# A change to a kernel

A Trainium2 kernel in raw Bass. Each change is traced through the code before it is run; then its result is given, and at the end why.

## The inputs

From the reference program:

~~~python
kernel_name = 'mk_decoder_preln_d1_seqx_r4_38d478'
~~~

The reference program's inputs, by name, type and shape:

~~~text
x: float32 [4, 512, 512]
ctx_1024: float32 [4, 512, 256]
L0_attn_W_DKV_w: float32 [128, 512]
L0_attn_W_DKV_b: float32 [128]
L0_attn_W_UK_w: float32 [2048, 128]
L0_attn_W_UK_b: float32 [2048]
L0_attn_W_UV_w: float32 [2048, 128]
L0_attn_W_UV_b: float32 [2048]
L0_attn_W_KR_w: float32 [64, 128]
L0_attn_W_KR_b: float32 [64]
L0_attn_W_DQ_w: float32 [384, 512]
L0_attn_W_DQ_b: float32 [384]
L0_attn_W_UQ_w: float32 [2048, 384]
L0_attn_W_UQ_b: float32 [2048]
L0_attn_W_QR_w: float32 [64, 128]
L0_attn_W_QR_b: float32 [64]
L0_attn_W_O_w: float32 [512, 2048]
L0_attn_W_O_b: float32 [512]
L0_xattn_Wq: float32 [128, 256]
L0_xattn_bq: float32 [128]
L0_xattn_Wk: float32 [128, 256]
L0_xattn_bk: float32 [128]
L0_ffn_router_w: float32 [8, 512]
L0_ffn_wg: float32 [8, 512, 352]
L0_ffn_wu: float32 [8, 512, 352]
L0_ffn_wd: float32 [8, 352, 512]
L0_ffn_sg: float32 [512, 704]
L0_ffn_su: float32 [512, 704]
L0_ffn_sd: float32 [704, 512]
~~~

## The kernel

This version passes the check below. Parts that the changes do not touch are left out, as marked.

~~~python
from contextlib import ExitStack
import concourse.bass as bass
from concourse import mybir
from concourse.alu_op_type import AluOpType as ALU
ACT = mybir.ActivationFunctionType
AX = mybir.AxisListType
F32 = mybir.dt.float32
F32R = mybir.dt.float32r
U32 = mybir.dt.uint32
I32 = mybir.dt.int32
P = 128
B, S, D = 4, 512, 512
QT = S // P
TT = B * QT
KD = D // P
# ... lines 16 to 20 left out
E, EH, NSH = 8, 352, 2
NE = E + NSH
KH = 3
HW = [128, 128, EH - 256]
EW = KD * 2 * EH + KH * D
LEAST = 2
SLOT_TILES = 2 * TT + E * LEAST
# ... lines 28 to 37 left out
def decoder_kernel(nc, x, proj_w, proj_b, heads_w, uq_b, uv_b, o_b, ctx_t, qk_w, qk_b,
                   router_w, gate_up_w, down_w, out):
    xv = x.rearrange("(t p) d -> p t d", p=P)
    ov = out.rearrange("(t p) d -> p t d", p=P)
    sorted_dram = nc.dram_tensor("sorted_rows", [(LAPS - 1) * FILL * P, D], F32, kind="Internal").ap()
    routed_dram = sorted_dram
    with ExitStack() as life:
        def sb(name, shape, dt=F32, stack=life):
            return stack.enter_context(nc.sbuf_tensor(name, shape, dt))
        def sem(name):
            return life.enter_context(nc.semaphore(name))
        resid = sb("resid", [P, TT, D])
        ident = sb("ident", [P, P])
        zero_rows = sb("zero_rows", [P, D])
        stats = sb("stats", [P, 2, QT, 6])
        moments = sb("moments", [P, 2, QT, 2])
# ... lines 54 to 61 stand in the diff
        latents = ExitStack()
        ckvT = sb("ckvT", [P, 2, B * S], F32R, latents)
        ckv = sb("ckv", [P, B, 2, QT, KVC], F32R, latents)
        n_sb = sb("n_sb", [P, 2, 2, 2, D], F32R, latents)
        cqT = sb("cqT", [P, 2, KQ, B * S], F32R, latents)
        pack = sb("pack", [P, PACK], F32, latents)
        m_sb = sb("m_sb", [P, 2, 2, QC], F32R, latents)
        qb_now = sb("qb_now", [P, 2], F32, latents)
        uqb = sb("uqb", [P, H], F32, latents)
        uvb = sb("uvb", [P, H], F32, latents)
        ob_cols = sb("ob_cols", [P, KD], F32, latents)
        ob_wide = pack[:, 0:KD * P]
        ob_row = pack[:, KD * P:KD * P + D]
        early = ExitStack()
        projw_raw = sb("projw_raw", [P, KD, D], F32, early)
        projw = sb("projw", [P, 2, KD, D], F32R, early)
        projb = sb("projb", [P, 1 + KQ], F32, early)
        xnT1 = sb("xnT1", [P, 2, 2, KD, S], F32R, early)
        xn1 = sb("xn1", [P, QT, D], F32, early)
        early.close()
        mid = ExitStack()
        qT = sb("qT", [P, 2, 2, S], F32R, mid)
        probs = sb("probs", [P, QT, S], F32, mid)
        pT = sb("pT", [P, 2, 2, QT, S], F32R, mid)
        mixT = sb("mixT", [P, 2, 2, 2, S], F32R, mid)
        mid.close()
# ... lines 88 to 94 stand in the diff
        qkw_raw = sb("qkw_raw", [P, KC, 2 * P], F32, late)
        qkw = sb("qkw", [P, 2, KC, 2 * P], F32R, late)
        qkb = sb("qkb", [P, 2], F32, late)
        qk3 = sb("qk3", [P, 2, 2, S], F32R, late)
        probs3 = sb("probs3", [P, QT, S], F32, late)
        pT3 = sb("pT3", [P, 2, 2, QT, S], F32R, late)
        xnT3 = sb("xnT3", [P, 2, 2, KD, S], F32R, late)
# ... lines 102 to 122 stand in the diff
        col16 = sb("col16", [P, TT], F32, last)
        col16b = sb("col16b", [P, TT], F32, last)
        tiles_of = sb("tiles_of", [P, E], F32, last)
        ends_a = sb("ends_a", [P, E], F32, last)
        ends_b = sb("ends_b", [P, E], F32, last)
        first_f = sb("first_f", [P, E + 1], F32, last)
        first_i = sb("first_i", [P, E + 1], I32, last)
        base = sb("base", [P, E], F32, last)
        choice_gate = sb("choice_gate", [P, 2, TT], F32, last)
        choice_slot = sb("choice_slot", [P, 2, TT], F32, last)
        choice_row = sb("choice_row", [P, 2, TT], U32, last)
        last.close()
        bank = [life.enter_context(nc.psum_tensor(f"bank{i}", [P, D], F32)) for i in range(8)]
        def trio(stage):
            return sem(f"{stage}_product"), sem(f"{stage}_high"), sem(f"{stage}_split")
        projw_loaded = sem("projw_loaded")
        bias_loaded = sem("bias_loaded")
        x_loaded = [sem(f"x_loaded{b}") for b in range(B)]
        ident_zero = sem("ident_zero")
        ident_ready = sem("ident_ready")
        var_ready = sem("var_ready")
        rstd_ready = sem("rstd_ready")
        vec_step = sem("vec_step")
        pack_loaded = sem("pack_loaded")
        fold_product, fold_high, fold_split = trio("fold")
        projw_high = sem("projw_high")
# ... lines 149 to 167 left out
        mixw_loaded = sem("mixw_loaded")
        ctx_loaded = [sem("ctx_loaded0"), sem("ctx_loaded1")]
        mixw_high = sem("mixw_high")
        ctx_high = sem("ctx_high")
        ctx_split = sem("ctx_split")
        norm3_ready = sem("norm3_ready")
        mix_product, mix_high, mix_split = trio("mix")
        scores3_ready = sem("scores3_ready")
        negmax3_ready = sem("negmax3_ready")
        exp3_done = sem("exp3_done")
        rowinv3_ready = sem("rowinv3_ready")
        probs3_ready = sem("probs3_ready")
# ... lines 180 to 187 stand in the diff
        gate_exp = sem("gate_exp")
        grids_ready = sem("grids_ready")
        picks_ready = sem("picks_ready")
        ranks_ready = sem("ranks_ready")
        slots_ready = sem("slots_ready")
        zero_ready = sem("zero_ready")
        zeroed = sem("zeroed")
        scattered = sem("scattered")
        ew_loaded = sem("ew_loaded")
        ew_high = sem("ew_high")
        ew_split = sem("ew_split")
        rows_loaded = sem("rows_loaded")
# ... lines 200 to 212 left out
        def mm3(pe, acc, lhs, rhs, first, final):
            pe.matmul(acc, lhs[1], rhs[0], start=first, stop=False)
            pe.matmul(acc, lhs[0], rhs[1], start=False, stop=False)
            return pe.matmul(acc, lhs[0], rhs[0], start=False, stop=final)
        def both(t, *index):
            return t[(slice(None), 0) + index], t[(slice(None), 1) + index]
        def f32(ap):
            return ap.bitcast(F32)
        ALL = slice(None)
# ... lines 222 to 260 left out
        def mixing(context, project, score, invert, turn, stats3, var3, center3, rows3, mix, add, var4, center4, rows4):
# ... lines 262 to 264 left out
            for s in range(QT):
                score(0, s)
                stats3(0, s)
                invert(0, s)
            var3(0)
            turn(0, 0)
            turn(0, 1)
            for s in range(QT):
                center3(0, s)
                if s < 2:
                    turn(0, 2 + s)
            for s in range(QT):
                rows3(0, s)
            for b in range(B):
                ahead, behind = b + 1 < B, b > 0
                if ahead:
                    project(b + 1)
# ... lines 282 to 298 stand in the diff
                if behind:
# ... lines 300 to 340 stand in the diff
        mix_no = {}
# ... lines 342 to 350 stand in the diff
            with eng.Fori(0, UNITS // LAP - 2) as lap:
                for u in range(LAP, 2 * LAP):
                    iteration(u, lap)
            for u in range(UNITS - LAP, UNITS + 3):
                iteration(u, 0)
        def hold(eng, s, value):
            if not isinstance(value, int) or value > 0:
                eng.wait_ge(s, value)
        def first_unit(eng, e):
            least = LEAST * e if isinstance(e, int) else LEAST
            return TT + eng.value_load(first_i[0:1, bass.ds(e, 1)], min_val=least, max_val=SLOT_TILES)
        def units(eng, begin, unit, end):
# ... lines 363 to 372 left out
            with eng.Fori(1, E) as e:
                expert(e, "routed")
            start = first_unit(eng, E)
# ... lines 376 to 380 left out
        block = life.enter_context(nc.Block())
        @block.sync
        def _(sp):
            def load_x(b):
                sp.dma_start(resid[:, QT * b:QT * (b + 1), :], xv[:, QT * b:QT * (b + 1), :]).then_inc(x_loaded[b], 16)
            def load_head(h):
                sp.dma_start(pack[:], heads_w[h]).then_inc(pack_loaded, 16)
            load_x(0)
            for dst, src in ((projb, proj_b), (uqb, uq_b), (uvb, uv_b), (ob_cols, o_b)):
                sp.dma_start(dst[:], src).then_inc(bias_loaded, 16)
# ... lines 391 to 393 left out
            sp.wait_ge(fold_product, 2)
            load_head(1)
            sp.wait_ge(fold_product, 4)
            load_head(2)
            sp.wait_ge(zero_ready, 1)
            def lap(pair, another=True):
                sp.wait_ge(att_product, splits["F", 4, 0] + PER_LAP * (pair - 1))
                load_head(2 * pair + 1)
                with sp.Fori((pair - 1) * FILL, (pair - 1) * FILL + FILL) as i:
                    sp.dma_start(sorted_dram[bass.ds(i * P, P), :], zero_rows[:]).then_inc(zeroed, 16)
                if another:
                    sp.wait_ge(att_product, splits["F", 6, 0] + PER_LAP * (pair - 1))
                    load_head(2 * pair + 2)
            with sp.Fori(1, LAPS - 1) as pair:
                lap(pair)
            lap(LAPS - 1, another=False)
# ... lines 410 to 416 stand in the diff
                sp.dma_start(ctx_raw[:, b % 2, :, :], ctx_t[:, :, b * S:(b + 1) * S]).then_inc(ctx_loaded[b % 2], 16)
            def load_rows(n, src):
                hold(sp, x_product, n)
                sp.dma_start(rows[:], src).then_inc(rows_loaded, 16)
            def sorted_rows(n):
                return sorted_dram[bass.ds((n - TT) * P, P), :]
            sp.wait_ge(norm4_ready, TT)
            load_rows(0, xn4[:, 0, :])
            with sp.Fori(1, TT) as n:
                load_rows(n, xn4[:, bass.ds(n, 1), :].rearrange("p o d -> p (o d)"))
            sp.wait_ge(slots_ready, 1)
            sp.wait_ge(scattered, 16 * 2 * TT)
            stop = first_unit(sp, E)
            load_rows(TT, sorted_dram[0:P, :])
            with sp.Fori(TT + 1, stop) as n:
                load_rows(n, sorted_rows(n))
            load_rows(stop, xn4[:, 0, :])
            with sp.Fori(1, TT) as t:
                load_rows(stop + t, xn4[:, bass.ds(t, 1), :].rearrange("p o d -> p (o d)"))
            sp.wait_ge(stored, 16 * TT)
        @block.gpsimd
        def _(pool):
# ... lines 439 to 445 left out
            pool.memset(ident[:], 0.0).then_inc(ident_zero, 1)
            pool.wait_ge(ident_zero, 1)
            pool.affine_select(out=ident[:], in_=ident[:], compare_op=ALU.not_equal, fill=1.0, base=0,
# ... lines 449 to 451 left out
            def iteration(u, lap):
                for s in range(QT):
# ... lines 454 to 459 left out
                    if outs_of(u, s) and outs_of(u, s)[0] >= (LAPS - 1) * B and u >= UNITS - LAP:
# ... lines 461 to 464 left out
                        pool.tensor_tensor(resid[:, t, :], resid[:, t, :], ob_row, ALU.add).then_inc(obias_added, 1)
# ... lines 466 to 480 left out
            def load_expert(pos):
                hold(pool, ew_split, pos)
                pool.dma_start(ew_raw[:, 0:KD * 2 * EH], gate_up_w[pos]).then_inc(ew_loaded, 16)
                for k in range(KH):
                    o = KD * 2 * EH + k * D
# ... lines 486 to 492 left out
            mixing(ctx_low, none, none, probs_tile, none, none, lambda b: inverse_std(0), none, none, none, none, var4_pool,
                   none, none)
            pool.wait_ge(mixed_added, TT)
            pool.iota(grid_i[:, 0], pattern=[[0, TT], [1, E]], base=0, channel_multiplier=0)
            pool.iota(grid_i[:, 1], pattern=[[P, TT], [0, E]], base=0, channel_multiplier=0)
            pool.memset(ones4[:], 1.0).then_inc(grids_ready, 1)
            pool.wait_ge(grids_ready, 1)
            pool.affine_select(out=tri[:], in_=ones4[:], compare_op=ALU.is_gt, fill=0.0, base=0,
# ... lines 501 to 506 left out
            for t in range(TT):
                for c in range(2):
                    pool.indirect_dma_start(sorted_dram, bass.IndirectOffsetOnAxis(ap=choice_row[:, c, t:t + 1], axis=0),
                                            xn4[:, t, :], None).then_inc(scattered, 16)
# ... lines 511 to 514 left out
            stop = first_unit(pool, E)
# ... lines 516 to 530 left out
        def _(act):
            def copy(dst, src, scale=1.0):
                return act.activation(dst, src, ACT.Copy, scale=scale)
            def fold_high_part(kind, j, slot, src):
                if kind == "M":
                    return copy(m_sb[:, 0, j, :], src[:, 0:QC], SCALE)
                return copy(n_sb[:, slot, 0, j, :], src[:])
            act.dma_start(projw_raw[:], proj_w).then_inc(projw_loaded, 16)
            act.wait_ge(projw_loaded, 16)
            copy(projw[:, 0, :, :], projw_raw[:]).then_inc(projw_high, 1)
            def rows_high(b, t):
                act.wait_ge(proj_product, proj_no["rows", b, t])
                copy(xnT1[:, b % 2, 0, :, t * P:(t + 1) * P],
                     bank[t % 2][:].rearrange("p (k c) -> p k c", k=KD)).then_inc(proj_high, 1)
# ... lines 545 to 549 left out
            def turned_part(b):
                act.wait_ge(turned, 2 * b + 1)
                copy(ckv[:, b, 0, :, :], bank[6][:].rearrange("p (k c) -> p k c", k=QT)).then_inc(turned_high, 1)
# ... lines 553 to 558 left out
            def iteration(u, lap):
                tiles = lap * (QT * LAP)
                for s in range(QT):
                    if has(u):
                        act.wait_ge(att_product, split_no("T", u, s, lap))
                        copy(pT[:, u % 2, 0, :, s * P:(s + 1) * P],
# ... lines 565 to 576 left out
                        kind, j = fold_of(u)
                        act.wait_ge(att_product, split_no("F", u, 0, lap))
                        fold_high_part(kind, j, (u // LAP + lap + 1) % 2, bank[4]).then_inc(att_high, 1)
                    if s == 3 and has(u - 1):
                        v = u - 1
                        act.wait_ge(att_product, split_no("V", v, 0, lap))
                        copy(mixT[:, v // 2 % 2, v % 2, 0, :], bank[5][:]).then_inc(att_high, 1)
            act.wait_ge(proj_split, B * (QT + 1 + KQ))
            laps(act, iteration)
            def expert_high(pos):
                act.wait_ge(ew_loaded, 64 * pos + 64)
                for rws, c0, c1 in ((P, 0, EW - D), (HW[2], EW - D, EW)):
# ... lines 589 to 596 stand in the diff
                if bias is None:
                    copy(dst, src.rearrange("p (k c) -> p k c", k=k)).then_inc(mix_high, 1)
                else:
                    act.activation(dst, src, ACT.Identity, bias=bias).then_inc(mix_high, 1)
            def ctx_part(b):
                act.wait_ge(ctx_loaded[b % 2], 16 * (b // 2 + 1))
                if b:
                    act.wait_ge(mix_product, mix_no["project", b - 1, 1])
                copy(ctxT[:, 0, :, :], ctx_raw[:, b % 2, :, :]).then_inc(ctx_high, 1)
            def project_part(b):
                for i in range(2):
                    high(qk3[:, i, 0, :], mix_no["project", b, i], qkb[:, i:i + 1])
            def exp_tile(b, s):
                n = QT * b + s
                act.wait_ge(negmax3_ready, n + 1)
                act.activation(probs3[:, s, :], bank[s % 2][:], ACT.Exp, bias=negmax[:, n % 8:n % 8 + 1],
                               accum_out=rowsum[:, n % 8:n % 8 + 1]).then_inc(exp3_done, 1)
            def turn_part(b, s):
                high(pT3[:, b % 2, 0, :, s * P:(s + 1) * P], mix_no["turn", b, s], k=QT)
# ... lines 616 to 622 stand in the diff
            mixing(ctx_part, project_part, exp_tile, none, turn_part, none, none, none, rows3_part, mix_part, none, none,
                   none, rows4_part)
            act.wait_ge(gate_shift, 1)
            act.activation(gate[:], gate[:], ACT.Exp).then_inc(gate_exp, 1)
            def x_part(n):
                act.wait_ge(x_product, n + 1)
                copy(xT[:, 0], bank[4][:].rearrange("p (k c) -> p k c", k=KD)).then_inc(x_high, 1)
            def silu(n):
                act.wait_ge(gu_ready, n + 1)
                act.activation(silu_g[:], bank[0][:, 0:EH], ACT.Silu).then_inc(silu_done, 1)
            def hid_part(n):
                act.wait_ge(hidT_product, n + 1)
                for k, rws in ((slice(0, 2), P), (slice(2, 3), HW[2])):
                    copy(hidT[0:rws, 0, k, :],
                         bank[2][0:rws, k.start * P:k.stop * P].rearrange("p (k c) -> p k c", c=P)).then_inc(hidT_high, 1)
            def take_routed(n):
                act.wait_ge(y_ready, n + 1)
                act.wait_ge(routed_stored, (n - TT + 1) * 16)
                copy(y_out[:], bank[3][:]).then_inc(y_taken, 1)
# ... lines 642 to 664 left out
        def _(dve):
# ... lines 666 to 672 left out
            def variance(which=0):
# ... lines 674 to 676 left out
                dve.tensor_scalar(vareps[:, which], moments[:, which, :, 1], LN_EPS, None, ALU.add).then_inc(var_ready, 1)
# ... lines 678 to 683 left out
            def normalize(xn, b, ready, tiles_free, tiles_free_value):
# ... lines 685 to 688 left out
                hold(dve, tiles_free, tiles_free_value)
                for s in range(QT):
                    center(xn[:, s, :], b, s, norm).then_inc(ready, 1)
            def low(dst, src, hi, scale=1.0):
                return dve.scalar_tensor_tensor(dst, src, scale, f32(hi), ALU.mult, ALU.subtract)
            def low_bias(dst, src, bias, hi):
                return dve.scalar_tensor_tensor(dst, src, bias, f32(hi), ALU.add, ALU.subtract)
            def fold_low_part(kind, h, j, slot, src):
                if kind == "M":
                    dve.tensor_scalar(qb_now[:, j:j + 1], src[:, QC:QC + 1], SCALE, None, ALU.mult)
                    dve.tensor_tensor(ob_cols[:], ob_cols[:], src[:, QC + 1:QC + 1 + KD], ALU.add)
                    return low(m_sb[:, 1, j, :], src[:, 0:QC], m_sb[:, 0, j, :], SCALE)
                return low(n_sb[:, slot, 1, j, :], src[:], n_sb[:, slot, 0, j, :])
            def rows_low(b, t):
                dve.wait_ge(proj_high, proj_no["rows", b, t])
                low(xnT1[:, b % 2, 1, :, t * P:(t + 1) * P], bank[t % 2][:].rearrange("p (k c) -> p k c", k=KD),
# ... lines 705 to 724 left out
            low(projw[:, 1, :, :], projw_raw[:], projw[:, 0, :, :]).then_inc(projw_split, 1)
            projections(rows_low, latent_low, turned_part, fold_first)
            def invert(n, lap):
                dve.wait_ge(exp_done, n + 1 + lap * (QT * LAP))
                dve.reciprocal(rowinv[:, n % 8:n % 8 + 1], rowsum[:, n % 8:n % 8 + 1]).then_inc(rowinv_ready, 1)
            def iteration(u, lap):
                tiles = lap * (QT * LAP)
                q, v = u + 2, u - 1
                for s in range(QT):
                    n = QT * (u + 1) + s
                    if has((n - 1) // QT):
                        invert(n - 1, lap)
# ... lines 737 to 740 left out
                    if has(u):
                        dve.wait_ge(att_high, split_no("T", u, s, lap))
                        low(pT[:, u % 2, 1, :, s * P:(s + 1) * P], bank[2 + s % 2][:].rearrange("p (k c) -> p k c", k=QT),
# ... lines 744 to 751 left out
                    if s == 1 and u == UNITS - LAP:
                        dve.wait_ge(att_split, split_no("F", u - 2, 0, 0))
                        for k in range(KD):
                            op = dve.tensor_copy(ob_wide[:, k * P:(k + 1) * P], ob_cols[:, k:k + 1].to_broadcast([P, P]))
                        op.then_inc(ob_spread, 1)
                    if s == 3 and u == UNITS - LAP:
                        dve.wait_ge(ob_product, 1)
                        dve.tensor_copy(ob_row, bank[4][:]).then_inc(ob_ready, 1)
                    if outs_of(u, s):
                        bb, i = outs_of(u, s)
                        m = QT * bb + i
                        t = QT * (bb % B) + i
                        dve.wait_ge(out_ready, m + 1 + lap * (QT * LAP // 2))
                        dve.tensor_tensor(resid[:, t, :], resid[:, t, :], bank[6 + m % 2][:], ALU.add).then_inc(out_added, 1)
                    if s == 3 and has(v):
                        dve.wait_ge(att_high, split_no("V", v, 0, lap))
                        low(mixT[:, v // 2 % 2, v % 2, 1, :], bank[5][:], mixT[:, v // 2 % 2, v % 2, 0, :]).then_inc(att_split, 1)
# ... lines 769 to 776 stand in the diff
                src = split_bank(n)[:]
                if bias is None:
                    low(dst, src.rearrange("p (k c) -> p k c", k=k), hi).then_inc(mix_split, 1)
                else:
                    low_bias(dst, src, bias, hi).then_inc(mix_split, 1)
            def project_low(b):
                for i in range(2):
                    split(qk3[:, i, 1, :], qk3[:, i, 0, :], mix_no["project", b, i], qkb[:, i:i + 1])
            def score_max(b, s):
                n = QT * b + s
                dve.wait_ge(scores3_ready, n + 1)
                dve.tensor_reduce(negmax[:, n % 8:n % 8 + 1], bank[s % 2][:], AX.X, ALU.max,
# ... lines 789 to 793 left out
            def part_low(t, b, s, n, k=KD):
                part = (slice(None), slice(s * P, (s + 1) * P))
                split(t[(ALL, b % 2, 1) + part], t[(ALL, b % 2, 0) + part], n, k=k)
            def turn_low(b, s):
                part_low(pT3, b, s, mix_no["turn", b, s], QT)
            def rows3_low(b, s):
                part_low(xnT3, b, s, mix_no["rows3", b, s])
            def stats3(b, s):
                dve.wait_ge(obias_added, QT * b + s + 1)
                stats_step["3", b] = own(row_stats(b, s))
# ... lines 804 to 806 left out
            def center3(b, s):
                if b:
                    dve.wait_ge(mix_product, mix_no["rows3", b - 1, s])
                center(xn3[:, s, :], b, s, norm_of["3", b]).then_inc(norm3_ready, 1)
            def add(b, s):
                t = QT * b + s
                dve.wait_ge(mixed_ready, t + 1)
                dve.tensor_tensor(resid[:, t, :], resid[:, t, :], bank[6 + t % 2][:], ALU.add).then_inc(mixed_added, 1)
                dve.wait_ge(mixed_added, t + 1)
                stats_step["4", b] = own(row_stats(b, s, 1))
            def var4(b):
                dve.wait_ge(vec_step, stats_step["4", b])
# ... lines 819 to 828 stand in the diff
                return row.unsqueeze(1).to_broadcast([P, TT, E])
            def then(op):
                dve.wait_ge(vec_step, own(op))
            dve.wait_ge(grids_ready, 2)
            then(dve.tensor_copy(expert_no[:], grid_i[:, 0]))
            then(dve.tensor_copy(tile_floor[:], grid_i[:, 1]))
            dve.wait_ge(logits_ready, TT)
            then(dve.tensor_copy(logit[:], bank[5][:, 0:TT * E].rearrange("p (t e) -> p t e", e=E)))
            then(dve.tensor_reduce(col16[:], logit[:], AX.X, ALU.max))
            dve.tensor_tensor(gate[:], logit[:], wide(col16[:]), ALU.subtract).then_inc(gate_shift, 1)
            dve.wait_ge(gate_exp, 1)
            then(dve.tensor_reduce(col16[:], gate[:], AX.X, ALU.add))
            then(dve.reciprocal(col16b[:], col16[:]))
            then(dve.tensor_tensor(gate[:], gate[:], wide(col16b[:]), ALU.mult))
            for t in range(TT):
                n = own(dve.max(top[:, t, :], gate[:, t, :]))
            dve.wait_ge(vec_step, n)
            for t in range(TT):
                n = own(dve.max_index(topi[:, t, :], top[:, t, :], gate[:, t, :]))
            dve.wait_ge(vec_step, n)
            then(dve.tensor_copy(topf[:], topi[:]))
            dve.tensor_tensor(pick0[:], expert_no[:], wide(topf[:, :, 0]), ALU.is_equal)
            then(dve.tensor_tensor(pick1[:], expert_no[:], wide(topf[:, :, 1]), ALU.is_equal))
            dve.tensor_tensor(pick[:], pick0[:], pick1[:], ALU.add).then_inc(picks_ready, 1)
            dve.wait_ge(picks_ready, 1)
            then(dve.tensor_tensor(gate[:], gate[:], pick[:], ALU.mult))
            then(dve.tensor_reduce(col16[:], gate[:], AX.X, ALU.add))
            then(dve.tensor_scalar(col16[:], col16[:], GATE_EPS, None, ALU.add))
            then(dve.reciprocal(col16b[:], col16[:]))
            then(dve.tensor_tensor(gate[:], gate[:], wide(col16b[:]), ALU.mult))
            dve.wait_ge(ranks_ready, 1)
            counts = bank[5][:, TT * E:2 * TT * E].rearrange("p (t e) -> p t e", e=E)
            dve.tensor_copy(rank[:], bank[5][:, 0:TT * E].rearrange("p (t e) -> p t e", e=E))
            then(dve.tensor_copy(sum_a[:], counts))
            def running(a, b, shape, size):
                d = 1
                while d < size:
                    dve.tensor_tensor(b[:, d:size], a[:, d:size], a[:, 0:size - d], ALU.add)
# ... lines 867 to 870 left out
            total, spare = running(sum_a, sum_b, None, TT)
            tokens_of = total[:, TT - 1, :]
            then(dve.tensor_tensor(spare[:], across(tokens_of), tile_floor[:], ALU.is_gt))
            then(dve.tensor_reduce(tiles_of[:], spare[:].rearrange("p t e -> p e t"), AX.X, ALU.add))
            then(dve.tensor_scalar(ends_a[:], tiles_of[:], float(LEAST), None, ALU.max))
            then(dve.tensor_copy(tiles_of[:], ends_a[:]))
            ends, _ = running(ends_a, ends_b, None, E)
            dve.memset(first_f[:, 0:1], 0.0)
            then(dve.tensor_copy(first_f[:, 1:E + 1], ends[:]))
# ... lines 880 to 882 left out
            then(dve.tensor_tensor(rank[:], rank[:], total[:], ALU.add))
            then(dve.tensor_tensor(rank[:], rank[:], counts, ALU.subtract))
            then(dve.tensor_tensor(rank[:], rank[:], across(base[:]), ALU.add))
            for c, chosen in enumerate((pick0, pick1)):
                then(dve.tensor_tensor(spare[:], chosen[:], gate[:], ALU.mult))
                then(dve.tensor_reduce(choice_gate[:, c, :], spare[:], AX.X, ALU.add))
                then(dve.tensor_tensor(spare[:], chosen[:], rank[:], ALU.mult))
                then(dve.tensor_reduce(choice_slot[:, c, :], spare[:], AX.X, ALU.add))
            dve.tensor_copy(choice_row[:], choice_slot[:]).then_inc(slots_ready, 1)
            def x_low(n):
                dve.wait_ge(x_high, n + 1)
                low(xT[:, 1], bank[4][:].rearrange("p (k c) -> p k c", k=KD), xT[:, 0]).then_inc(x_split, 1)
# ... lines 895 to 897 left out
            def hid_low(n):
                dve.wait_ge(hidT_high, 2 * n + 2)
                for k, rws in ((slice(0, 2), P), (slice(2, 3), HW[2])):
                    low(hidT[0:rws, 1, k, :], bank[2][0:rws, k.start * P:k.stop * P].rearrange("p (k c) -> p k c", c=P),
                        hidT[0:rws, 0, k, :]).then_inc(hidT_split, 1)
            def take(n, tile, stage):
                row = resid[:, bass.ds(tile, 1), :].rearrange("p o d -> p (o d)")
                dve.wait_ge(y_ready, n + 1)
                dve.tensor_tensor(row, row, bank[3][:], ALU.add).then_inc(y_taken, 1)
                if stage == "combined":
                    dve.wait_ge(gathered, 32 * (tile + 1))
                    dve.wait_ge(y_taken, n + 1)
                    for c in range(2):
                        if c:
                            dve.wait_ge(combining, tile + 1)
                        dve.scalar_tensor_tensor(row, picked[:, bass.ds(tile % 2, 1), c, :].rearrange("p o d -> p (o d)"),
                                                 choice_gate[:, c, bass.ds(tile, 1)], row,
                                                 ALU.mult, ALU.add).then_inc(combined if c else combining, 1)
# ... lines 916 to 931 left out
        def _(pe):
            def fold(kind, h, acc):
                if kind == "M":
                    for r in range(KQ):
                        pe.matmul(acc[:, r * P:(r + 1) * P], pack[:, O_UQ + r * P:O_UQ + (r + 1) * P],
                                  pack[:, O_UK:O_UK + KVC], start=True, stop=True)
                    pe.matmul(acc[:, QC:QC + 1], pack[:, O_UK:O_UK + KVC], uqb[:, bass.ds(h, 1)], start=True, stop=True)
                    for k in range(KD):
                        op = pe.matmul(acc[:, QC + 1 + k:QC + 2 + k], pack[:, O_WO + k * P:O_WO + (k + 1) * P],
                                       uvb[:, bass.ds(h, 1)], start=True, stop=True)
                    return op
                return pe.matmul(acc[:], pack[:, O_UV:O_UV + KVC], pack[:, O_WO:O_WO + D], start=True, stop=True)
            def rows_turn(b, t):
# ... lines 945 to 947 left out
                for k in range(KD):
                    op = pe.transpose(bank[t % 2][:, k * P:(k + 1) * P], xn1[:, t, k * P:(k + 1) * P], ident[:])
                op.then_inc(proj_product, 1)
            def latent(b, m):
# ... lines 952 to 957 left out
                for k in range(KD):
                    op = mm3(pe, bank[2 + m][:], both(projw, k, slice(m * P, (m + 1) * P)), both(xnT1[:, b % 2], k, ALL),
                             k == 0, k == KD - 1)
                op.then_inc(proj_product, 1)
            def turn(b):
                pe.wait_ge(proj_split, proj_no["latent", b, 0])
                if b < 2:
                    pe.wait_ge(fold_split, 2 * b + 2)
                if b:
                    pe.wait_ge(turned_high, b)
                    pe.wait_ge(turned_low, b)
                for part in range(2):
                    for t in range(QT):
                        c = b * S + t * P
                        op = pe.transpose(bank[6 + part][:, t * P:(t + 1) * P], f32(ckvT[:, part, c:c + P]), ident[:])
                    op.then_inc(turned, 1)
# ... lines 974 to 983 left out
            projections(rows_turn, latent, turn, fold_first)
# ... lines 985 to 987 left out
            def iteration(u, lap):
# ... lines 989 to 993 left out
                for s in range(QT):
                    if has(u + 1):
                        n = QT * (u + 1) + s
                        hold(pe, exp_done, n - 1 + tiles)
                        mm3(pe, bank[s % 2][:], both(qT[:, (u + 1) % 2], slice(s * P, (s + 1) * P)),
                            both(ckvT, slice(b_s * S, (b_s + 1) * S)), True, True).then_inc(scores_ready, 1)
                    if has(u):
# ... lines 1001 to 1004 left out
                        for k in range(QT):
                            op = pe.transpose(bank[2 + s % 2][:, k * P:(k + 1) * P], probs[:, s, k * P:(k + 1) * P], ident[:])
                        op.then_inc(att_product, 1)
                    if has(q) and s in (0, 2):
# ... lines 1009 to 1015 left out
                        for k in ((0, 1) if s == 0 else (2,)):
                            op = mm3(pe, bank[4][:], both(m_sb, q % 2, slice(k * P, (k + 1) * P)),
                                     both(cqT, k, slice(b_q * S, (b_q + 1) * S)), k == 0, k == KQ - 1)
# ... lines 1019 to 1026 left out
                    if s == 3 and u == UNITS - LAP:
                        pe.wait_ge(att_split, split_no("Q", q, 0, lap))
                        pe.wait_ge(ob_spread, 1)
                        for k in range(KD):
                            op = pe.matmul(bank[4][:, k * P:(k + 1) * P], ob_wide[:, k * P:(k + 1) * P], ident[:],
                                           start=True, stop=True)
                        op.then_inc(ob_product, 1)
                    if has(v):
# ... lines 1035 to 1038 left out
                        op = mm3(pe, bank[5][:], both(ckv[:, b_v], s, ALL), both(pT[:, v % 2], s, ALL), s == 0, s == QT - 1)
                        if s == QT - 1:
                            op.then_inc(att_product, 1)
                    if outs_of(u, s):
                        bb, i = outs_of(u, s)
                        m = QT * bb + i
                        pe.wait_ge(att_split, split_no("V", 2 * bb + 1, 0, lap))
                        hold(pe, out_added, m - 1 + lap * (QT * LAP // 2))
                        slot = (bb // B + lap) % 2
                        for j in range(2):
                            op = mm3(pe, bank[6 + m % 2][:], both(mixT[:, bb % 2, j], slice(i * P, (i + 1) * P)),
                                     (n_sb[:, slot, 0, j, :], n_sb[:, slot, 1, j, :]), j == 0, j == 1)
# ... lines 1051 to 1058 stand in the diff
                for i in range(2):
                    acc = begin_split(mix_no["project", b, i])
                    for k in range(KC):
                        op = mm3(pe, acc[:], both(qkw, k, slice(i * P, (i + 1) * P)), both(ctxT, k, ALL),
                                 k == 0, k == KC - 1)
                    op.then_inc(mix_product, 1)
            def scores3(b, s):
                n = QT * b + s
                if s == 0:
                    pe.wait_ge(mix_split, mix_no["project", b, 1])
                hold(pe, exp3_done, n - 1)
                mm3(pe, bank[s % 2][:], both(qk3[:, 0], slice(s * P, (s + 1) * P)), both(qk3[:, 1], ALL), True, True).then_inc(scores3_ready, 1)
            def rows3(b, s):
                pe.wait_ge(norm3_ready, QT * b + s + 1)
                acc = begin_split(mix_no["rows3", b, s])
                for k in range(KD):
                    op = pe.transpose(acc[:, k * P:(k + 1) * P], xn3[:, s, k * P:(k + 1) * P], ident[:])
                op.then_inc(mix_product, 1)
            def turn3(b, s):
                pe.wait_ge(probs3_ready, QT * b + s + 1)
                acc = begin_split(mix_no["turn", b, s])
                for k in range(QT):
                    op = pe.transpose(acc[:, k * P:(k + 1) * P], probs3[:, s, k * P:(k + 1) * P], ident[:])
                op.then_inc(mix_product, 1)
            def mix3(b, s):
                t = QT * b + s
                if s == 0:
                    pe.wait_ge(mix_split, max(mix_no["turn", b, QT - 1], mix_no["rows3", b, QT - 1]))
                hold(pe, mixed_added, t - 1)
                for k in range(QT):
                    op = mm3(pe, bank[6 + t % 2][:], both(xnT3[:, b % 2], k, slice(s * P, (s + 1) * P)),
                             both(pT3[:, b % 2], k, ALL), k == 0, k == QT - 1)
# ... lines 1091 to 1108 stand in the diff
            logits(B - 1, QT - 1)
            pe.wait_ge(gate_shift, 1)
            def turn_rows(n):
                pe.wait_ge(rows_loaded, 16 * n + 16)
                hold(pe, x_split, n)
                for k in range(KD):
                    op = pe.transpose(bank[4][:, k * P:(k + 1) * P], rows[:, k * P:(k + 1) * P], ident[:])
                op.then_inc(x_product, 1)
            def gate_up(n, slot):
                pe.wait_ge(x_split, n + 1)
                for half in range(2):
                    for k in range(KD):
                        o = k * 2 * EH + half * EH
                        op = mm3(pe, bank[half][:, 0:EH], both(xT, k, ALL), (ew[:, slot, 0, o:o + EH], ew[:, slot, 1, o:o + EH]),
                                 k == 0, k == KD - 1)
                op.then_inc(gu_ready, 1)
            def turn_hid(n):
                pe.wait_ge(hid_ready, n + 1)
                hold(pe, hidT_split, 2 * n)
                for k in range(KH):
                    op = pe.transpose(bank[2][0:HW[k], k * P:(k + 1) * P], hid[:, k * P:k * P + HW[k]], ident[:])
                op.then_inc(hidT_product, 1)
            def down(n, slot):
                pe.wait_ge(hidT_split, 2 * n + 2)
                hold(pe, y_taken, n)
                for k in range(KH):
                    o = KD * 2 * EH + k * D
                    rws = HW[k]
                    op = mm3(pe, bank[3][:], (hidT[0:rws, 0, k, :], hidT[0:rws, 1, k, :]),
# ... lines 1138 to 1157 left out
            pe.matmul(bank[5][:, 0:TT * E], tri[:], pick[:].rearrange("p t e -> p (t e)"), start=True, stop=True)
            pe.matmul(bank[5][:, TT * E:2 * TT * E], ones4[:], pick[:].rearrange("p t e -> p (t e)"), start=True,
                      stop=True).then_inc(ranks_ready, 1)
            units(pe, begin, unit, end)
def kernel(**inputs):
# ... lines 1163 to 1176 left out
    data = {
# ... lines 1178 to 1187 left out
        "router_w": tiles(f["router_w"].T),
        "gate_up_w": gu.reshape(NE, KD, P, 2 * EH).transpose(0, 2, 1, 3).reshape(NE, P, KD * 2 * EH),
# ... lines 1190 to 1198 left out
~~~

## The check

Each version is built for the chip and then run in the instruction-level simulator with its race detector on. The run must end, and the outputs must be finite and agree with the reference within bounds. A version can fail by a data race, a semaphore race, a deadlock, NaN or inf, wrong values, a read of memory that it has not written, or a refusal by the build. The simulator fills memory that was never written with NaN and refuses most reads of bytes that still belong to an earlier tile.

## Change 1, to the kernel above

~~~diff
--- before.py
+++ after.py
@@ -54,8 +54,7 @@
         rstd = sb("rstd", [P, 2, QT])
         vareps = sb("vareps", [P, 2, QT])
         neg_half = sb("neg_half", [P, QT])
-        routw_raw = sb("routw_raw", [P, KD, E])
-        routw = sb("routw", [P, 2, KD, E], F32R)
+        routw = sb("routw", [P, KD, E])
         negmax = sb("negmax", [P, 8])
         rowsum = sb("rowsum", [P, 8])
         rowinv = sb("rowinv", [P, 8])
@@ -88,7 +87,7 @@
         latents.close()
         late = ExitStack()
         xn4 = sb("xn4", [P, TT, D], F32, late)
-        xT4 = sb("xT4", [P, 2, 2, KD, P], F32R, late)
+        xT4 = sb("xT4", [P, QT, KD, P], F32, late)
         xn3 = sb("xn3", [P, QT, D], F32, late)
         ctx_raw = sb("ctx_raw", [P, 2, KC, S], F32, late)
         ctxT = sb("ctxT", [P, 2, KC, S], F32R, late)
@@ -102,21 +101,20 @@
         late.close()
         last = ExitStack()
         last.enter_context(nc.sbuf_tensor("xn4_kept", [P, TT, D], F32))
-        last.enter_context(nc.sbuf_tensor("xT4_kept", [P, 2, 2, KD, P], F32R))
-        xT = xT4[:, 0]
         rows = sb("rows", [P, D], F32, last)
         silu_g = sb("silu_g", [P, EH], F32, last)
         hid = sb("hid", [P, EH], F32, last)
         y_out = sb("y_out", [P, D], F32, last)
         tri = sb("tri", [P, P], F32, last)
         ones4 = sb("ones4", [P, P], F32, last)
+        xT = sb("xT", [P, 2, KD, P], F32R, last)
+        (logit, gate, pick, pick0, pick1, expert_no, tile_floor, rank, sum_a,
+         sum_b) = (sb(f"grid{i}", [P, TT, E], F32, last) for i in range(10))
         ew_raw = sb("ew_raw", [P, EW], F32, last)
         ew = sb("ew", [P, 2, 2, EW], F32R, last)
         hidT = sb("hidT", [P, 2, KH, P], F32R, last)
         picked = sb("picked", [P, 2, 2, D], F32, last)
         grid_i = sb("grid_i", [P, 2, TT, E], I32, last)
-        (logit, gate, pick, pick0, pick1, expert_no, tile_floor, rank, sum_a,
-         sum_b) = (sb(f"grid{i}", [P, TT, E], F32, last) for i in range(10))
         top = sb("top", [P, TT, 8], F32, last)
         topi = sb("topi", [P, TT, 8], U32, last)
         topf = sb("topf", [P, TT, 8], F32, last)
@@ -180,8 +178,8 @@
         mixed_ready = sem("mixed_ready")
         mixed_added = sem("mixed_added")
         rout_loaded = sem("rout_loaded")
-        rout_high = sem("rout_high")
-        rout_split = sem("rout_split")
+        rows4_turned = sem("rows4_turned")
+        rows4_taken = sem("rows4_taken")
         norm4_ready = sem("norm4_ready")
         logits_ready = sem("logits_ready")
         gate_shift = sem("gate_shift")
@@ -282,17 +280,16 @@
                     if b + 2 < B:
                         context(b + 2)
                 mix(b, 0)
-                if ahead:
-                    score(b + 1, 0)
-                    stats3(b + 1, 0)
-                    stats3(b + 1, 1)
-                    invert(b + 1, 0)
-                    score(b + 1, 1)
                 if behind:
                     center4(b - 1, 0)
                     center4(b - 1, 1)
                     rows4(b - 1, 0)
                 if ahead:
+                    score(b + 1, 0)
+                    score(b + 1, 1)
+                    stats3(b + 1, 0)
+                    invert(b + 1, 0)
+                    stats3(b + 1, 1)
                     invert(b + 1, 1)
                 add(b, 0)
                 mix(b, 1)
@@ -300,41 +297,40 @@
                     rows4(b - 1, 1)
                 if ahead:
                     score(b + 1, 2)
+                    score(b + 1, 3)
                     stats3(b + 1, 2)
+                    invert(b + 1, 2)
                     stats3(b + 1, 3)
+                    invert(b + 1, 3)
                     var3(b + 1)
-                    invert(b + 1, 2)
-                    score(b + 1, 3)
                 if behind:
                     center4(b - 1, 2)
                     center4(b - 1, 3)
-                    rows4(b - 1, 2)
-                if ahead:
-                    invert(b + 1, 3)
                 add(b, 1)
                 mix(b, 2)
                 if behind:
+                    rows4(b - 1, 2)
+                if ahead:
+                    for s in range(QT):
+                        center3(b + 1, s)
+                    rows3(b + 1, 0)
+                    rows3(b + 1, 1)
+                    turn(b + 1, 0)
+                add(b, 2)
+                mix(b, 3)
+                if behind:
                     rows4(b - 1, 3)
                 if ahead:
-                    turn(b + 1, 0)
-                    center3(b + 1, 0)
-                    center3(b + 1, 1)
                     turn(b + 1, 1)
-                    rows3(b + 1, 0)
-                    rows3(b + 1, 1)
-                add(b, 2)
-                mix(b, 3)
-                if ahead:
+                    rows3(b + 1, 2)
                     turn(b + 1, 2)
-                    center3(b + 1, 2)
-                    center3(b + 1, 3)
+                    rows3(b + 1, 3)
                     turn(b + 1, 3)
-                    rows3(b + 1, 2)
-                    rows3(b + 1, 3)
                 add(b, 3)
                 var4(b)
             for s in range(QT):
                 center4(B - 1, s)
+            for s in range(QT):
                 rows4(B - 1, s)
         def none(*_):
             pass
@@ -342,9 +338,9 @@
         def count_mix(kind):
             return lambda *step: mix_no.update({(kind,) + step: len(mix_no) + 1})
         mixing(none, lambda b: [count_mix("project")(b, i) for i in range(2)], none, none, count_mix("turn"), none, none,
-               none, count_mix("rows3"), none, none, none, none, count_mix("rows4"))
+               none, count_mix("rows3"), none, none, none, none, none)
         def split_bank(n):
-            return bank[2 + n % 3]
+            return bank[2 + n % 2]
         def laps(eng, iteration):
             for u in range(-2, LAP):
                 iteration(u, 0)
@@ -410,7 +406,7 @@
             sp.wait_ge(att_product, splits["Q", UNITS - 1, 0])
             sp.dma_start(qkw_raw[:], qk_w).then_inc(mixw_loaded, 16)
             sp.dma_start(qkb[:], qk_b).then_inc(mixw_loaded, 16)
-            sp.dma_start(routw_raw[:], router_w).then_inc(rout_loaded, 16)
+            sp.dma_start(routw[:], router_w).then_inc(rout_loaded, 16)
             for b in range(B):
                 if b >= 2:
                     sp.wait_ge(ctx_split, b - 1)
@@ -589,8 +585,6 @@
                     copy(ew[0:rws, pos % 2, 0, c0:c1], ew_raw[0:rws, c0:c1]).then_inc(ew_high, 1)
             act.wait_ge(mixw_loaded, 32)
             copy(qkw[:, 0, :, :], qkw_raw[:]).then_inc(mixw_high, 1)
-            act.wait_ge(rout_loaded, 16)
-            copy(routw[:, 0, :, :], routw_raw[:]).then_inc(rout_high, 1)
             def high(dst, n, bias=None, k=KD):
                 act.wait_ge(mix_product, n)
                 src = split_bank(n)[:]
@@ -616,7 +610,8 @@
             def rows3_part(b, s):
                 high(xnT3[:, b % 2, 0, :, s * P:(s + 1) * P], mix_no["rows3", b, s])
             def rows4_part(b, s):
-                high(xT4[:, s % 2, 0], mix_no["rows4", b, s])
+                act.wait_ge(rows4_turned, QT * b + s + 1)
+                copy(xT4[:, s], bank[4][:].rearrange("p (k c) -> p k c", k=KD)).then_inc(rows4_taken, 1)
             def mix_part(b, s):
                 if (b, s) == (B - 1, 2):
                     expert_high(0)
@@ -769,8 +764,6 @@
             laps(dve, iteration)
             dve.wait_ge(mixw_high, 1)
             low(qkw[:, 1, :, :], qkw_raw[:], qkw[:, 0, :, :]).then_inc(mixw_high, 1)
-            dve.wait_ge(rout_high, 1)
-            low(routw[:, 1, :, :], routw_raw[:], routw[:, 0, :, :]).then_inc(rout_split, 1)
             stats_step, norm_of = {}, {}
             def split(dst, hi, n, bias=None, k=KD):
                 dve.wait_ge(mix_high, n)
@@ -819,10 +812,8 @@
                 norm_of["4", b] = variance(1)
             def center4(b, s):
                 center(xn4[:, QT * b + s, :], b, s, norm_of["4", b], 1).then_inc(norm4_ready, 1)
-            def rows4_low(b, s):
-                split(xT4[:, s % 2, 1], xT4[:, s % 2, 0], mix_no["rows4", b, s])
             mixing(none, project_low, score_max, invert3, turn_low, stats3, var3, center3, rows3_low, none, add, var4,
-                   center4, rows4_low)
+                   center4, none)
             def wide(col):
                 return col.unsqueeze(2).to_broadcast([P, TT, E])
             def across(row):
@@ -1051,8 +1042,9 @@
                         op.then_inc(out_ready, 1)
             laps(pe, iteration)
             pe.wait_ge(mixw_high, 2)
+            pe.wait_ge(rout_loaded, 16)
             def begin_split(n):
-                hold(pe, mix_split, n - 3)
+                hold(pe, mix_split, n - 2)
                 return split_bank(n)
             def project3(b):
                 pe.wait_ge(ctx_split, b + 1)
@@ -1091,18 +1083,18 @@
                 op.then_inc(mixed_ready, 1)
             def logits(b, s):
                 t = QT * b + s
-                pe.wait_ge(mix_split, mix_no["rows4", b, s])
+                pe.wait_ge(rows4_taken, t + 1)
                 for k in range(KD):
-                    op = mm3(pe, bank[5][:, t * E:(t + 1) * E], both(xT4[:, t % 2], k, ALL), both(routw, k, ALL),
-                             k == 0, k == KD - 1)
+                    op = pe.matmul(bank[5][:, t * E:(t + 1) * E], xT4[:, s, k], routw[:, k],
+                                   start=k == 0, stop=k == KD - 1)
                 op.then_inc(logits_ready, 1)
             def rows4(b, s):
                 t = QT * b + s
                 pe.wait_ge(norm4_ready, t + 1)
-                acc = begin_split(mix_no["rows4", b, s])
+                hold(pe, rows4_taken, t)
                 for k in range(KD):
-                    op = pe.transpose(acc[:, k * P:(k + 1) * P], xn4[:, t, k * P:(k + 1) * P], ident[:])
-                op.then_inc(mix_product, 1)
+                    op = pe.transpose(bank[4][:, k * P:(k + 1) * P], xn4[:, t, k * P:(k + 1) * P], ident[:])
+                op.then_inc(rows4_turned, 1)
                 if t:
                     logits((t - 1) // QT, (t - 1) % QT)
             mixing(none, project3, scores3, none, turn3, none, none, none, rows3, mix3, none, none, none, rows4)
~~~

### Trace

1. The hunks in order.
 - `routw_raw` and the split `routw` become one F32 `routw` [P, KD, E].
 - `xT4` becomes [P, QT, KD, P] F32, in the `late` stack.
 - In `last`, the placeholder `xT4_kept` goes; `xT` becomes its own tensor after `ones4`; the ten grids move ahead of `ew_raw`.
 - Semaphores `rout_high` and `rout_split` go; `rows4_turned` and `rows4_taken` come.
 - `mixing` is reordered; `rows4` leaves the `mix_no` count; `split_bank` uses banks 2 and 3.
 - The router DMA targets `routw`, and its ACT and DVE split is removed.
 - `rows4_part` copies bank 4 to `xT4[:, s]`; `rows4_low` goes.
 - PE waits `rout_loaded`; `begin_split` holds n - 2; `logits` is one plain F32 matmul per k; `rows4` transposes into bank 4.

2. Router operand. Is `routw` written before its first read? SP's `sp.dma_start(routw[:], router_w).then_inc(rout_loaded, 16)` writes it, and PE's `pe.wait_ge(rout_loaded, 16)` precedes all mixing work. Matmul operands are both F32 in SBUF and the destination is bank 5 in PSUM. Per t, k = 0 starts and k = 3 stops, on columns 8t to 8t + 8. The Trainium skill on PSUM says a `first_mm` clears bits and not data, and the groups run one after another, so finished columns keep their values. This one closes.

3. Split banks. Kinds left in `mix_no` are project, turn and rows3. Step n uses bank 2 + n % 2, and PE holds `mix_split` at n - 2, the previous user of the same bank. For n = 1 and 2 there is no hold; n = 3 needs split 1, and split 1 is DVE's read of bank 3, which follows ACT's `mix_high`. One dictionary, filled by one walk through `mixing`, serves PE, ACT and DVE, so numbers agree. Nothing is lost by two banks but overlap.

4. Bank 4 handshake. Tile t: PE holds `rows4_taken` at t, transposes, increments `rows4_turned` to t + 1; ACT waits t + 1, copies, increments `rows4_taken`. For t = 0 there is no hold, but an earlier `ob_row` copy from bank 4 precedes much later norms: DVE issues it before `center4(0, 0)`, whose `norm4_ready` PE needs. DVE finishing order is not needed on that alone: `obias_added` waits seen by `stats3` follow the bias row. t = 7: hold 7, free after tile 6. t = 15: hold 15. `xT4[:, s]` reuse: ACT's copy for t = 4 waits `rows4_turned` 5, and PE issued `logits` of tiles 0 to 2 before, and tile 3's only after; slot 0 was read by tile 0's logits long before. PE matmuls complete in program order, so that closes.

5. Loop order. Could the reshuffle make a cycle? Middle trip b = 1: PE runs `mix(1, 0)`, `rows4(0, 0)`, `score(2, 0)`, `score(2, 1)`. `rows4(0, 0)` needs `center4(0, 0)`, which DVE now issues before the score maxima, after `var4(0)` of the earlier trip. ACT takes `rows4_part(0, 0)` before the exponentials, matching PE. `score(2, 2)` (n = 10) holds `exp3_done` at 9, the exponential of n = 8, already issued. `mix(1, 2)` (t = 6) holds `mixed_added` at 5, from `add(1, 0)`. Then `center3(2, s)` precedes `rows3(2, 0)` on DVE, with PE's use of `xn3` for batch 1 waited through `mix_product`. No cycle shows in these lines. Last trip b = 3 has no ahead; four `center4` then four `rows4`, which PE and ACT walk alike.

6. The overlay in `last`. `late` starts where `last` starts, after `latents.close()`. `xn4` is 16 × 512 × 4 = 32768 bytes, kept by `xn4_kept`. After it in `late`, `xT4` is 4 × 4 × 128 × 4 = 8192 bytes: offsets 0 to 8192. In `last` nothing keeps those now: `rows` 0 to 2048, `silu_g` to 3456, `hid` to 4864, `y_out` to 6912, `tri` to 7424, `ones4` to 7936, `xT` to 12032, the grids (10 × 512) to 17152, `ew_raw` (17408) to 34560. Formerly `xT4_kept` held 0 to 8192 and these began past it, over `xn3`. So `rows` is exactly `xT4[:, 0]`, and `tri`, `ones4` and the first 256 bytes of `xT` lie in `xT4[:, 3]` (6144 to 8192). Each writer must now be ordered after the last logits.

7. `rows` against `xT4[:, 0]`. Does SP wait for the logits? Its lines are `sp.wait_ge(norm4_ready, TT)` and `load_rows(0, xn4[:, 0, :])`; the latter's `hold(sp, x_product, 0)` waits for nothing. `norm4_ready` reaches 16 when DVE ends `center4(3, 3)`. DVE runs the four final centers back to back. Tile 12 meanwhile goes PE transpose (after count 13), ACT `copy(xT4[:, 0], ...)`, then PE `logits(3, 0)`, issued only inside `rows4(3, 1)`. Nothing among these three leads to count 16, so the DMA write of bytes 0 to 2048 is unordered with an ACT write and with a PE read.

8. `ones4` and `tri` against `xT4[:, 3]`. Pool's printed lines: `pool.wait_ge(mixed_added, TT)`, two iotas, `pool.memset(ones4[:], 1.0)`. `mixed_added` is 16 after `add(3, 3)`, ahead of `var4(3)` and all of batch 3's centers. Pool's `var4_pool` role lies in partly unseen lines, but it serves the variance that the centers consume, so it cannot wait for their result. ACT's `copy(xT4[:, 3], ...)` for t = 15 comes after center 15 and PE's turn; it writes 6144 to 8192, over `ones4` and `tri`. No wait joins Pool's memset and that copy in either direction. If the copy lands later, the rank matmul reads transposed rows in place of ones, so values would be damaged as well.

9. Remaining places. `xT` over `xT4[:, 3]`: `x_part` waits `x_product`, which PE gives after `logits(B - 1, QT - 1)`; it closes. `silu_g`, `hid` and `y_out` are also downstream of PE work issued after that. The grids lie over `xn3` and the start of `ctx_raw`; DVE's `expert_no` and `tile_floor` copies wait `grids_ready` 2, after the last mixing, and `xn3` is finished with then. `ew_raw` moves by 1024 bytes to begin in `ctx_raw`; the wait that starts its DMA is in left-out lines.

10. Forecast. Arithmetic, banks and handshakes hold. What fails is the removed `xT4_kept`: the row load and Pool's `ones4` memset each overlap `xT4` accesses that no semaphore orders, on every schedule. The race detector should report a data race before any value is compared.

Verdict before the run: it fails with a data race (chance of passing: 4 in 100).

### Result

The version failed with a data race.

~~~text
RaceCondition: Single-core race (core 0)
WRITE(ones4) without proper synchronization with prior op WRITE(xT4) which is Activation instruction #785, but this WRITE is only synchronized with Activation instructions through #781.
Prior Instruction I-1966 : ACT Activation wait:S[rows4_turned]>=12 out=[dt.float32@xT4_set+1536:[[2048, 128], [1, 512]]] in=[dt.float32@bank4_set:[[512, 128], [1, 512]], 0, 1, 0] func=ActivationFunctionType.Copy  update:S[rows4_taken]++1
Current Instruction I-704 :  PL Memset out=[dt.float32@ones4_set:[[128, 128], [1, 128]]] mode=Const constant=1065353216  update:S[grids_ready]++1
~~~

## Trying a fix

Step 8 found this: Pool's I-704 `ones4` memset against ACT's I-1966. Offset 1536 is `xT4[:, 3]`, and `rows4_turned` >= 12 makes it tile 11, earlier than the step's tile 15. Both Pool and step 7's row load must wait for all sixteen logits.

~~~diff
--- before.py
+++ after.py
@@ -418,4 +418,5 @@
                 return sorted_dram[bass.ds((n - TT) * P, P), :]
             sp.wait_ge(norm4_ready, TT)
+            sp.wait_ge(logits_ready, TT)
             load_rows(0, xn4[:, 0, :])
             with sp.Fori(1, TT) as n:
@@ -492,4 +493,5 @@
             pool.iota(grid_i[:, 0], pattern=[[0, TT], [1, E]], base=0, channel_multiplier=0)
             pool.iota(grid_i[:, 1], pattern=[[P, TT], [0, E]], base=0, channel_multiplier=0)
+            pool.wait_ge(logits_ready, TT)
             pool.memset(ones4[:], 1.0).then_inc(grids_ready, 1)
             pool.wait_ge(grids_ready, 1)
~~~

`logits_ready` reaches 16 only after PE's last logits, which waited for `rows4_taken` 16, so every ACT write and PE read of `xT4` precedes the memset, `tri` and the row DMA. Logits need neither `ones4` nor `rows`, so no cycle appears, and the layout is unchanged. The remaining risk is `ew_raw` and `ew`, 1024 bytes further on than before, behind left-out waits; they likely cover the same tensors. A pass is more likely than not. Chance of passing: 80 in 100.

The patched version passed the check.

The run bears out the two waits only together, and it met no further fault; it was not run on a chip. The patch cures the fault, keeping the change's layout; Pool's `ones4` setup and the first row load no longer overlap the last logits. "must wait for all sixteen logits" is too strong for `rows`: on `xT4[:, 0]` tile 12's logits come last, so count 13 suffices.

## Why change 1 failed

The rule is in the message: a write by one engine needs synchronization with another engine's prior write of the same bytes. Before the change `xT4_kept` supplied what no wait did, by keeping `rows`, `tri` and `ones4` off `xT4`. A chip would be exposed too (not run): the Trainium skill's architecture page calls unsynced concurrent access a real hazard, and a late copy would replace the ones that the rank matmul reads.

The trace in hindsight. The forecast was right, and by the right cause. Steps 6 and 8 decided it: the byte map, and the finding that `mixed_added` 16 orders Pool behind no late copy into `xT4[:, 3]`. Step 6's last sentence is too strong: `rows` needs only tile 12's logits, the last on its bytes. Step 8 argued from the copy for t = 15; the one reported is an earlier copy into the same slot, just as unordered. Its remark on `var4_pool` rested on left-out lines, and the race report settles that doubt. Step 9 left the start of the `ew_raw` DMA open; the patched version keeps that layout and passes, so the move by 1024 bytes raised no fault. Step 7's second race, `rows` over `xT4[:, 0]`, is in no message; the patched version closes it with SP's `logits_ready` wait.

To carry over. When a change puts tensors on an older buffer's bytes, as by removing a placeholder that kept them, add up the new offsets and, for each tensor now on those bytes, check that its first write is ordered after the old buffer's last write and read of the bytes they share, not merely after an earlier stage of the same loop.
